# A change to a kernel

A Trainium2 kernel in raw Bass. Each change is traced through the code before it is run; then its result is given, and at the end why.

## The inputs

From the reference program:

~~~python
kernel_name = 'mk_gnn_resnorm_d4_gnn_r64_2c5da3'
~~~

The reference program's inputs, by name, type and shape:

~~~text
x: float32 [50000, 160]
src: int32 [25000]
dst: int32 [25000]
edge_attr_16: float32 [25000, 16]
edge_attr_4: float32 [25000, 4]
edge_attr_8: float32 [25000, 8]
node_vec1: float32 [50000, 1]
L0_gnn_Wfc1: float32 [16, 64]
L0_gnn_Wfc2: float32 [64, 192]
L0_gnn_Wsc0: float32 [64, 64]
L0_gnn_Wsc1: float32 [32, 32]
L0_gnn_Wl1_0: float32 [64, 64]
L0_gnn_Wl1_1: float32 [32, 32]
L0_gnn_Wl2_s: float32 [96, 64]
L0_gnn_Wl2_v: float32 [96, 32]
L0_gnn_Wa: float32 [96, 1]
L1_gnn_gamma_s: float32 [64]
L1_gnn_beta_s: float32 [64]
L1_gnn_gamma_v: float32 [32]
L1_gnn_Ws_src: float32 [64, 64]
L1_gnn_Wv_src: float32 [32, 32]
L1_gnn_Ws_dst: float32 [64, 64]
L1_gnn_Wv_dst: float32 [32, 32]
L1_gnn_W_rbf: float32 [16, 224]
L1_gnn_W_alpha: float32 [96, 64]
L1_gnn_alpha_dot: float32 [1, 4, 16]
L1_gnn_Ws_val: float32 [96, 64]
L1_gnn_Wv_val: float32 [128, 32]
L1_gnn_Wg: float32 [64, 32]
L1_gnn_w2_ss: float32 [64]
L1_gnn_w2_sv: float32 [64]
L1_gnn_w2_vs: float32 [32]
L1_gnn_w2_vv0: float32 [32]
L1_gnn_w2_vv1: float32 [32]
L1_gnn_Ws_vlin: float32 [96, 64]
L1_gnn_Wv_vlin: float32 [128, 32]
L1_gnn_Wps: float32 [64, 64]
L1_gnn_Wpv: float32 [32, 32]
L2_gnn_W1_s: float32 [64, 64]
L2_gnn_W1_v: float32 [32, 32]
L2_gnn_fc_w1: float32 [8, 64]
L2_gnn_fc_b1: float32 [64]
L2_gnn_fc_w2: float32 [64, 192]
L2_gnn_fc_b2: float32 [192]
L2_gnn_W2_s: float32 [96, 96]
L2_gnn_W2_v: float32 [96, 32]
L2_gnn_Wsc_s: float32 [64, 96]
L2_gnn_Wsc_v: float32 [32, 32]
L3_gnn_sc_w0: float32 [64, 64]
L3_gnn_sc_w1: float32 [32, 32]
L3_gnn_lin1_w0: float32 [64, 64]
L3_gnn_lin1_w1: float32 [32, 32]
L3_gnn_fc_w1: float32 [8, 64]
L3_gnn_fc_w2: float32 [64, 192]
L3_gnn_lin2_w0: float32 [96, 64]
L3_gnn_lin2_w1: float32 [96, 32]
L3_gnn_lin3_w: float32 [96, 1]
~~~

## The kernel

This version passes the check below. Parts that the changes do not touch are left out, as marked.

~~~python
import concourse.bass as bass
from concourse import mybir
from contextlib import ExitStack
import math
N = 50000
E = 25000
D = 160
CS, CV = 64, 32
TILE = 128
T = 4
GE = TILE * T
NG = -(-E // GE)
NG += NG % 2
EP = NG * GE
NC = -(-N // GE)
AW = 192
NB = 4
# ... lines 18 to 25 left out
R3, R8, R32, R96 = 3 ** -0.5, 1 / 8, 32 ** -0.5, 96 ** -0.5
# ... lines 27 to 35 left out
SM = dict(b1=0, b2=1, gamma_s=3, gamma_v=4, beta=5, ss=6, sv=7, vs=8, vv0=9, vv1=10)
NSMALL = 11
R2 = 2 ** -0.5
ATT = dict(MS=(1.0, "gamma_s"), M1=(1.0, "gamma_v"), M2=(1.0, "gamma_v"),
           B1=(1.0, None), B2=(1.0, None), C=(1.0, None), D=(1.0, None), F=(1.0, None), G=(1.0, None),
           A1=(1.0, None), A2=(R3, None),
           WG=(1.0, None), V0=(1.0, None), V1=(1.0, None), VC=(1.0, None), VF=(R2, None), VG=(-R2, None),
           US=(0.5, "ss"), UV=(0.5, "sv"), HD=(0.5 * R3, "vv0"), H0=(0.5, "vs"),
           HF=(0.5 * R2, "vv1"), HG=(-0.5 * R2, "vv1"), PS=(1.0, None), PV=(1.0, None), S64=(1.0, None), S96=(1.0, None))
ATT_BLOCKS = list(ATT)
NW1 = len(ATT_BLOCKS)
ORDER = [("NT0", 2, "nt_copied", 3, 1), ("NT1", 2, "nt_copied", 3, 2), ("NT2", 2, "nt_copied", 3, 3),
         ("MS", 2, "m_copied", 2, 1), ("MV", 2, "m_copied", 2, 2),
         ("AV", 3, "leaky", 1, 1), ("VV", 3, "gated", 1, 1), ("GT", 3, "gate_t", 1, 1),
         ("XS", 4, "hx_s", 1, 1), ("XV", 4, "hx_v", 1, 1), ("GS", 4, "scan_s", 1, 1), ("GV", 4, "scan_v", 1, 1),
         ("B1", 2, "prods", 6, 1), ("B2", 2, "prods", 6, 2), ("C", 2, "prods", 6, 3),
         ("D", 2, "prods", 6, 4), ("F", 2, "prods", 6, 5), ("G", 2, "prods", 6, 6),
         ("PS", 4, "p_copied", 2, 1), ("PV", 4, "p_copied", 2, 2),
# ... lines 54 to 59 stand in the diff
def steps(eng, count, body, lead=6, lag=3):
    for s in range(lead):
        body(s, s % 2)
    with eng.Fori(lead, count - 1, 2) as s:
        body(s, 0)
        body(s + 1, 1)
    for s in range(count, count + lag):
        body(s, s % 2)
def gnn_kernel(nc, t, out, layers=4):
    ctx = ExitStack()
    with ctx:
        def sb(name, shape, dt=fp32, scope=ctx):
            return scope.enter_context(nc.sbuf_tensor(name, shape, dt))
        def sems(prefix, names):
            return {n: ctx.enter_context(nc.semaphore(f"{prefix}_{n}")) for n in names.split()}
        x_table = [t["x"]] + [nc.dram_tensor(f"x_layer{l}", (N, D), fp32).ap() for l in (1, 2, 3)] + [out]
        if layers < 4:
            x_table[layers] = out
        agg_table = nc.dram_tensor("aggregates", (N, AW), fp32).ap()
        weights = sb("weights", [128, len(BLOCKS), 128])
# ... lines 80 to 85 stand in the diff
        ones_row = sb("ones_row", [1, GE])
        src_i = sb("src_index", [128, EP // TILE], i32)
        dst_i = sb("dst_index", [128, EP // TILE], i32)
        last_i = sb("last_index", [128, EP // TILE], i32)
        y_col = sb("sh_columns", [128, EP // TILE, 4])
        ya_col = sb("sh_times_attr", [128, EP // TILE, 4])
        a_src = sb("attr_of_src", [128, EP // TILE])
        goes_on = sb("segment_goes_on", [128, EP], u8)
        def V(name):
            return wl1[:, ATT_BLOCKS.index(name), :]
        def W(layer, name):
            return weights[:, BLOCKS.index((layer, name)), :]
# ... lines 98 to 105 stand in the diff
        sum_s = sb("running_scalars", [96, 2, GE])
        sum_v = sb("running_vectors", [96, 2, GE])
        agg_out = sb("agg_out", [128, 2, T, AW])
        with ExitStack() as part:
            gathered_d = sb("gathered_dst", [128, 2, T, D], scope=part)
            idx_dst = sb("gather_index_dst", [128, 2, T], i32, scope=part)
# ... lines 112 to 143 left out
            ex = heads("exp_a", [GE])
            den = heads("denominator", [2, GE])
            rden = heads("reciprocal_denominator", [GE])
        with ExitStack() as part:
            row_i = sb("dst_rows", [128, 2, GE + 1], i32, scope=part)
            attr_t = sb("edge_attr_rows", [16, 2, GE], scope=part)
# ... lines 150 to 155 stand in the diff
        with ExitStack() as part:
            x_in = sb("x_chunk", [128, NB, T, D + 1], scope=part)
# ... lines 158 to 165 stand in the diff
            res = sb("residual", [128, NB, T, D], scope=part)
            stats = sb("ln_stats", [128, 2, T, 6], scope=part)
            mv = sb("ln_mean_var", [128, NB, T, 2], scope=part)
            var_eps = sb("ln_var_eps", [128, 2, T], scope=part)
            rstd = sb("ln_rstd", [128, NB, T], scope=part)
            neg_mean = sb("ln_minus_mean", [128, 2, T], scope=part)
            shift = sb("ln_minus_mean_rstd", [128, NB, T], scope=part)
            turn = sb("angle_turns", [128, 2, 2, T], scope=part)
            turn_k = sb("angle_whole_turns", [128, 2, 2, T], scope=part)
            trig = sb("cos_sin", [128, 2, 2, T], scope=part)
            turned = sb("cos_sin_times_attr", [128, 2, 2, T], scope=part)
        psum = ctx.enter_context(nc.psum_tensor("psum", [128, 8, GE], fp32))
# ... lines 178 to 184 stand in the diff
        EDGE = {0: conv_sems, 2: conv_sems, 3: conv_sems}
        EDGE[1] = sems("edge1", "a_less_max agg aggr applied applied_v av_mm beta av_read back carried carry decay den "
                                "den_e eps ex gate_t gated gather0 gather1 gs_mm gt_mm gv_mm hs hs_mm hv hv_mm "
                                "hx_s hx_v index index_used leaky m_copied maxed ms ms_mm mv_mm neg gamma nt "
# ... lines 189 to 196 stand in the diff
                return {}
            n = {name: NG for name in conv_sems}
            n.update(gather0=32 * NG, gather1=32 * NG, scatter0=32 * NG, scatter1=32 * NG, attr0=16 * NG, attr1=16 * NG)
            if l:
                n.update(ya=0, aprod=0, fact=0)
            return n
        def chunks_of(b):
            return len(range(b, NC, NB))
        def node_counts(l):
            n = {name: NC for name in node_sems}
# ... lines 207 to 214 stand in the diff
        base = {}
        def begin(l):
            base.clear()
            for group, counts in ((conv_sems, edge_counts), (node_sems, node_counts)):
                for name, sem in group.items():
                    base[sem.name] = sum(counts(k).get(name, 0) for k in range(l))
        def wait(eng, sem, value):
            if not isinstance(value, int) or value > 0:
                eng.wait_ge(sem, value + base.get(sem.name, 0))
        def at(sem, value):
            return value + base.get(sem.name, 0)
        def held(eng, value, sem=None):
            eng.lower_val(value + (base.get(sem.name, 0) if sem is not None else 0))
            return value
        block = ctx.enter_context(nc.Block())
        def apart(eng):
            eng.wait_ge(P["consts"], 3)
        def apart_from(eng, value):
            held(eng, value)
            apart(eng)
        def setup_sync(eng):
# ... lines 236 to 241 stand in the diff
            eng.dma_start(y_col[:, :, :].rearrange("p t c -> p (t c)"), t["sh_cols"]).then_inc(P["cols_in"], 16)
            def row(s, par):
                if live(s, 0, NG):
                    if not isinstance(s, int) or s >= 2:
                        held(eng, s - 1)
                        apart(eng)
                        wait(eng, P["rows_done"], s - 1)
                    eng.dma_start(row_i[:, par, :],
                                  t["dst_row"][0:1, bass.ds(s * GE, GE + 1)].to_broadcast([128, GE + 1]))\
                       .then_inc(P["rows_in1"] if par else P["rows_in0"], 16)
            steps(eng, NG, row, lag=0)
        def setup_tensor(eng):
            eng.wait_ge(P["weights_in"], 32)
            eng.wait_ge(P["small_in"], 16)
            eng.matmul(bank(0)[:, 0:1], V("MS"), small[:, SM["beta"]:SM["beta"] + 1], start=True, stop=True)\
               .then_inc(P["beta"], 1)
            eng.wait_ge(P["scaled1"], n_scaled1)
            eng.wait_ge(P["consts"], 3)
            eng.matmul(bank(3)[:, 0:1], V("US"), ones_col[:, :], start=True, stop=True)
            eng.matmul(bank(4)[:, 0:1], V("UV"), ones_col[:, :], start=True, stop=True).then_inc(P["beta"], 1)
        def setup_gpsimd(eng):
            eng.memset(ones_col[:, :], 1.0).then_inc(P["consts"], 1)
# ... lines 264 to 269 stand in the diff
                              base=0, pattern=[[-1, 128]], channel_multiplier=1).then_inc(P["ident"], 1)
        def setup_scalar(eng):
            eng.wait_ge(P["zeroed"], 1)
            zeros = agg_out[:, :, :, :].rearrange("p a t c -> p (a t c)")
            rows = 8 * TILE
            for c in range(N // rows):
                eng.dma_start(agg_table[c * rows:(c + 1) * rows, :].rearrange("(p j) c -> p (j c)", p=128),
                              zeros).then_inc(P["table_zeroed"], 16)
            left = N - N // rows * rows
            eng.dma_start(agg_table[N - left:N, :].rearrange("(p j) c -> p (j c)", j=8), zeros[0:left // 8, :])\
               .then_inc(P["table_zeroed"], 16)
        table_zeroed = 16 * (N // (8 * TILE) + 1)
        def setup_vector(eng):
            eng.wait_ge(P["weights_in"], 32)
            n = 0
            for layer, name in BLOCKS:
                scale = CONV[layer]["scale"][name]
                if scale != 1.0:
                    eng.tensor_scalar(W(layer, name), W(layer, name), scale, None, ALU.mult).then_inc(P["scaled"], 1)
                    n += 1
            eng.wait_ge(P["small_in"], 16)
            eng.wait_ge(P["beta"], 1)
            for name, (scale, col) in ATT.items():
                if col:
                    eng.tensor_scalar(V(name), V(name), scale, small[:, SM[col]:SM[col] + 1], ALU.mult, ALU.mult)\
                       .then_inc(P["scaled1"], 1)
                elif scale != 1.0:
                    eng.tensor_scalar(V(name), V(name), scale, None, ALU.mult).then_inc(P["scaled1"], 1)
            eng.tensor_copy(bias[:, 0:1], bank(0)[:, 0:1])
# ... lines 299 to 304 stand in the diff
            eng.wait_ge(P["eq"], 1)
            eng.scalar_tensor_tensor(out=last_i[:, :], in0=same, scalar=BIG, in1=dst_i[:, :],
                                     op0=ALU.mult, op1=ALU.add).then_inc(P["last"], 1)
            eng.wait_ge(P["last"], 1)
            eng.tensor_scalar(dst_i[:, :], dst_i[:, :], float(N - 1), None, ALU.min).then_inc(P["clamp"], 1)
            def row(s, par):
                if live(s, 0, NG):
                    sem = P["rows_in1"] if par else P["rows_in0"]
                    wait(eng, sem, (s - par) * 8 + 16)
                    eng.tensor_tensor(goes_on[:, bass.ds(s * GE, GE)], row_i[:, par, 1:GE + 1], row_i[:, par, 0:GE],
                                      ALU.is_equal).then_inc(P["rows_done"], 1)
            steps(eng, NG, row, lag=0)
        n_scaled1 = sum(v != (1.0, None) for v in ATT.values())
        n_scaled = sum(CONV[l]["scale"][b] != 1.0 for l, b in BLOCKS)
        TA, TB, H, OS, OV2, OV3, E1, E2 = range(8)
        W1, W2, R0 = TA, TB, OS
        def edge_sync(eng, l):
# ... lines 322 to 325 left out
            def step(s, par):
                if live(s, 0, NG):
# ... lines 328 to 333 left out
                    eng.dma_start(attr_t[0:K, par, :], t[f"attr{K}"][:, bass.ds(s * GE, GE)]).then_inc(sem, 16)
                    eng.dma_start(y_rows[:, par, :], t["sh_big"][96:192, bass.ds(s * GE, GE)]).then_inc(sem, 16)
            steps(eng, NG, step, lag=0)
        def edge_gpsimd(eng, l):
# ... lines 338 to 345 left out
            def step(s, par):
                held(eng, N - 1)
                if live(s, 0, NG):
# ... lines 349 to 353 left out
                    eng.tensor_copy(idx_src[:, par, :], src_i[:, bass.ds(g * T, T)]).then_inc(S["index"], 1)
# ... lines 355 to 358 left out
                    eng.wait_ge(S["index"], at(S["index"], now))
# ... lines 360 to 363 left out
                if live(s, 3, NG):
# ... lines 365 to 367 left out
                    if isinstance(g, int) and g == 0 and l == 0:
                        eng.wait_ge(P["table_zeroed"], table_zeroed)
                    read, now = held(eng, (g - q) * 32, sem), held(eng, g + 1, S["agg"])
                    apart(eng)
                    wait(eng, sem, read)
                    eng.tensor_copy(idx_last[:, q, :], last_i[:, bass.ds(g * T, T)]).then_inc(S["index_used"], 1)
# ... lines 374 to 381 left out
        def edge_scalar(eng, l):
# ... lines 383 to 385 left out
            ns = {0: 64, 2: 96, 3: 64}[l]
            y = y_col if l == 2 else ya_col
            if l == 2:
                eng.wait_ge(P["small_in"], 16)
            def step(s, par):
# ... lines 391 to 400 left out
                if live(s, 1, NG):
# ... lines 402 to 405 left out
                    eng.activation(xt2[:, :], bank(TB), ACT.Copy).then_inc(S["xt_copied"], 1)
# ... lines 407 to 419 left out
                if live(s, 2, NG) and l:
# ... lines 421 to 425 left out
                    rows = agg_out[:, par]
# ... lines 427 to 433 left out
        def edge_tensor(eng, l):
# ... lines 435 to 437 left out
            if l == 0:
                eng.wait_ge(P["scaled"], n_scaled)
                eng.wait_ge(P["ident"], 1)
                eng.wait_ge(P["consts"], 3)
            def step(s, par):
# ... lines 443 to 468 left out
                if live(s, 1, NG):
                    g = s - 1
                    eng.wait_ge(S["hidden"], at(S["hidden"], g + 1))
                    eng.wait_ge(S["xt_copied"], at(S["xt_copied"], g + 1))
                    eng.matmul(bank(W1), W(l, "W1")[0:64, :], hid[:, :], start=True, stop=True)
                    eng.matmul(bank(W2), W(l, "W2")[0:64, :], hid[:, :], start=True, stop=True).then_inc(S["w_mm"], 1)
                    wait(eng, S["products"], g)
                    eng.matmul(bank(E1), W(l, "E1"), xt1[:, :], start=True, stop=True)
                    eng.matmul(bank(E2), W(l, "E2"), xt2[:, :], start=True, stop=True).then_inc(S["e_mm"], 1)
# ... lines 478 to 488 left out
        def edge_vector(eng, l):
# ... lines 490 to 496 left out
            def step(s, par):
                if live(s, 0, NG):
# ... lines 499 to 501 left out
                    if l == 0:
                        a = gathered[:, par, :, D:D + 1]
                        eng.tensor_copy(a_src[:, tiles].unsqueeze(2), a).then_inc(S["aprod"], 1)
# ... lines 505 to 509 left out
                    if l == 2:
                        eng.tensor_copy(scaled[:, par, :, 0:64], gathered[:, par, :, 0:64]).then_inc(S["xa"], 1)
# ... lines 512 to 521 left out
                    eng.tensor_reduce(scaled[:, par, :, 224:256], prod4, AX.X, ALU.add).then_inc(S["xq"], 1)
                if live(s, 2, NG):
                    g = s - 2
                    cols = bass.ds(g * GE, GE)
# ... lines 526 to 531 left out
                    eng.tensor_tensor_scan(sum_s[0:rows_s, par, :], goes_on[0:rows_s, cols], bank(OS, rows_s),
                                           0.0 if first else sum_s[0:rows_s, 1 - par, GE - 1:GE],
                                           ALU.mult, ALU.add).then_inc(S["scan_s"], 1)
                    eng.wait_ge(S["vec_y"], at(S["vec_y"], g + 1))
                    wait(eng, S["scan_v"], g)
                    eng.tensor_tensor(vec_m[:, :], vec_y[:, :], bank(OV3, 96), ALU.add).then_inc(S["vec_m"], 1)
                    eng.wait_ge(S["vec_m"], at(S["vec_m"], g + 1))
                    eng.tensor_tensor_scan(sum_v[:, par, :], goes_on[0:96, cols], vec_m[:, :],
                                           0.0 if first else sum_v[:, 1 - par, GE - 1:GE],
                                           ALU.mult, ALU.add).then_inc(S["scan_v"], 1)
# ... lines 542 to 548 left out
                if live(s, 2, NG) and l == 0:
# ... lines 550 to 553 left out
                    if isinstance(g, int) and g == 0:
                        eng.wait_ge(P["table_zeroed"], table_zeroed)
                    r = psum[:, R0:R0 + 2, :].rearrange("p a (b c) -> p (a b) c", c=256)
                    f = fact[:, par]
                    eng.reciprocal(f[:, 0, :].unsqueeze(2), r[:, :, 65:66]).then_inc(S["fact"], 1)
# ... lines 559 to 564 left out
                    rows = agg_out[:, par]
# ... lines 566 to 585 left out
        def pbank(name, rows=128):
# ... lines 587 to 589 left out
        def attn_sync(eng):
            S = EDGE[1]
            stored(eng, 0)
            def step(s, par):
                if live(s, 0, NG):
                    cols = bass.ds(s * GE, GE)
# ... lines 596 to 608 left out
        def attn_gpsimd(eng):
            S = EDGE[1]
            stored(eng, 0)
            def step(s, par):
                held(eng, N - 1)
                if live(s, 1, NG):
                    g, q = s - 1, 1 - par
                    eng.wait_ge(S["eps"], at(S["eps"], 2 * g + 2))
                    eng.tensor_tensor(ln_r[:, q].rearrange("p a b c -> p (a b c)"),
                                      ln_var[:, q].rearrange("p a b c -> p (a b c)"), minus_half[:, :], ALU.pow)\
                       .then_inc(S["rstd"], 1)
                if live(s, 0, NG):
# ... lines 621 to 625 left out
                    eng.tensor_copy(idx_src[:, par, :], src_i[:, bass.ds(g * T, T)]).then_inc(S["index"], 1)
                    apart(eng)
                    wait(eng, S["applied_v"], before)
                    wait(eng, S["applied"], before)
                    eng.wait_ge(S["index"], at(S["index"], now))
# ... lines 631 to 650 left out
        def attn_scalar(eng):
            S = EDGE[1]
            eng.wait_ge(P["bias"], 1)
            def step(s, par):
# ... lines 655 to 665 left out
                if live(s, 3, NG):
# ... lines 667 to 672 left out
                    eng.activation(lk, pbank("AV", 64), ACT.Copy, scale=0.2).then_inc(S["av_read"], 1)
                    eng.wait_ge(S["gt_mm"], at(S["gt_mm"], g + 1))
                    wait(eng, S["gated"], g)
                    eng.activation(gt[:, :], pbank("GT", 96), ACT.Tanh, scale=0.5).then_inc(S["gate_t"], 1)
                if live(s, 1, NG):
                    g, q = s - 1, 1 - par
                    eng.wait_ge(S["rstd"], at(S["rstd"], g + 1))
# ... lines 680 to 685 left out
                if live(s, 4, NG):
# ... lines 687 to 689 left out
                    eng.activation(us[:, :], pbank("PS", 64), ACT.Copy).then_inc(S["p_copied"], 1)
                    eng.wait_ge(S["p_mm"], at(S["p_mm"], 2 * g + 2))
                    eng.activation(uv[:, :], pbank("PV", 96), ACT.Copy).then_inc(S["p_copied"], 1)
# ... lines 693 to 700 left out
                if live(s, 4, NG):
# ... lines 702 to 704 left out
                    rows = agg_out[:, par]
# ... lines 706 to 710 left out
        def attn_tensor(eng):
# ... lines 712 to 717 left out
            def step(s, par):
                A, B, C = live(s, 2, NG), live(s, 3, NG), live(s, 4, NG)
                a, b_, c = s - 2, s - 3, s - 4
                if A:
                    apart(eng)
                    eng.wait_ge(S["applied"], at(S["applied"], a + 1))
# ... lines 724 to 801 left out
        def attn_vector(eng):
# ... lines 803 to 805 left out
            def step(s, par):
                if live(s, 4, NG):
# ... lines 808 to 810 left out
                    eng.tensor_tensor(h_s[:, :], xs_y[:, :], pbank("HS", 64), ALU.add).then_inc(S["hs"], 1)
                    eng.wait_ge(S["hv_mm"], at(S["hv_mm"], g + 1))
                    eng.wait_ge(S["uv_y"], at(S["uv_y"], g + 1))
                    eng.tensor_tensor(h_v[:, :], xv_y[:, :], pbank("HV", 96), ALU.add).then_inc(S["hv"], 1)
# ... lines 815 to 819 left out
                if live(s, 4, NG):
# ... lines 821 to 825 left out
                    eng.tensor_tensor_scan(den[:, par, :], dec, ex, 0.0 if first else den[:, 1 - par, GE - 1:GE],
                                           ALU.mult, ALU.add).then_inc(S["den"], 1)
                    eng.wait_ge(S["den"], at(S["den"], g + 1))
                    eng.tensor_scalar(rden, den[:, par, :], 1e-16, None, ALU.add).then_inc(S["den_e"], 1)
# ... lines 830 to 836 left out
                if live(s, 1, NG):
# ... lines 838 to 843 left out
                    op.then_inc(S["stats"], 1)
                    apart_from(eng, g + 1)
                    eng.wait_ge(S["stats"], at(S["stats"], g + 1))
# ... lines 847 to 850 left out
                    op.then_inc(S["aggr"], 1)
                    eng.wait_ge(S["aggr"], at(S["aggr"], g + 1))
                    wait(eng, S["rstd"], g - 1)
                    eng.tensor_scalar(ln_var[:, q, :, :, 0], ln_mv[:, q, :, :, 0, 1], EPS, None, ALU.add)\
                       .then_inc(S["eps"], 1)
# ... lines 856 to 858 left out
                    eng.tensor_tensor(ln_sq[:, :, :], ln_sq[:, :, :], ln_mv[:, q, :, :, 1, 1], ALU.add).then_inc(S["ms"], 1)
                    eng.wait_ge(S["ms"], at(S["ms"], g + 1))
                    eng.tensor_scalar(ln_var[:, q, :, :, 1], ln_sq[:, :, :], 3.0, EPS, ALU.mult, ALU.add)\
                       .then_inc(S["eps"], 1)
# ... lines 863 to 866 left out
                if live(s, 3, NG):
# ... lines 868 to 871 left out
                    eng.scalar_tensor_tensor(out=vg[:, :], in0=gt[:, :], scalar=1.0, in1=pbank("VV", 96),
                                             op0=ALU.add, op1=ALU.mult).then_inc(S["gated"], 1)
                    eng.wait_ge(S["gated"], at(S["gated"], g + 1))
# ... lines 875 to 907 left out
                if live(s, 1, NG):
                    g, q = s - 1, 1 - par
                    eng.wait_ge(S["rstd"], at(S["rstd"], g + 1))
# ... lines 911 to 916 left out
                    op.then_inc(S["applied"], 1)
                if live(s, 3, NG):
# ... lines 919 to 926 left out
                    eng.tensor_tensor_scan(a_max[:, q, 1:GE + 1], neg[:, :], pbank("US", 68)[64:68, :], a_max[:, q, 0:1],
                                           ALU.add, ALU.max).then_inc(S["maxed"], 1)
                    eng.wait_ge(S["maxed"], at(S["maxed"], g + 1))
                    wait(eng, S["decay"], g)
                    eng.tensor_tensor(carried[:, :], a_max[:, q, 0:GE], neg[:, :], ALU.add).then_inc(S["carried"], 1)
# ... lines 932 to 936 left out
                if live(s, 3, NG):
                    g, q = s - 3, 1 - par
                    eng.wait_ge(S["a_less_max"], at(S["a_less_max"], g + 1))
                    eng.scalar_tensor_tensor(out=xs_y[:, :], in0=pbank("US", 64), scalar=bias[0:64, 1:2],
                                             in1=y_big[0:64, q, 0, :], op0=ALU.add, op1=ALU.mult).then_inc(S["us_y"], 1)
                    eng.wait_ge(S["uv_mm"], at(S["uv_mm"], g + 1))
                    eng.scalar_tensor_tensor(out=xv_y[:, :], in0=pbank("UV", 96), scalar=bias[0:96, 2:3],
                                             in1=y_big[:, q, 1, :], op0=ALU.add, op1=ALU.mult).then_inc(S["uv_y"], 1)
# ... lines 945 to 954 left out
        TURN, USE = 2, 3
        def summed(l):
            return 4 if l == 2 else 3
# ... lines 958 to 967 left out
        def loaded(l, c, b):
            return (c - b) * (16 // NB) * loads[l] + 16 * loads[l]
        def node_sync(eng, l):
            S = NODE[l]
            def step(s, par):
                if live(s, 0, NC):
                    c = s
                    sem = S[f"load{par}"]
# ... lines 976 to 978 left out
                    wait(eng, S["res"], c - 3)
                    if l != 1:
                        wait(eng, S["transposed"], c - 3)
                    rows = bass.ds(chunk(c), GE)
                    if l == 0:
                        eng.dma_start(x_in[:, par, :, :].rearrange("p j c -> p (j c)"),
                                      x_table[0][rows, :].rearrange("(p j) c -> p (j c)", j=T)).then_inc(sem, 16)
# ... lines 986 to 988 left out
                    eng.dma_start(agg_in[:, par, :, 0:agg_cols[l]],
                                  agg_table[rows, 0:agg_cols[l]].rearrange("(p j) c -> p j c", j=T)).then_inc(sem, 16)
                lag = summed(l) + 3
                if live(s, lag, NC):
                    c, b = s - lag, (par - lag) % NB
                    held(eng, c + 1, S["applied"])
                    apart(eng)
                    eng.wait_ge(S["applied"], at(S["applied"], c + 1))
                    if isinstance(c, int) and c == NC - 1:
                        wait(eng, S[f"store{(NC - 2) % NB}"], 16 * chunks_of((NC - 2) % NB))
                    eng.dma_start(x_table[l + 1][bass.ds(chunk(c), GE), :].rearrange("(p j) c -> p (j c)", j=T),
                                  y_out[:, b, :, :].rearrange("p j c -> p (j c)")).then_inc(S[f"store{b}"], 16)
            scattered(eng, l)
            if l in (0, 3):
                eng.dma_start(attr_all[:, :], t["node_attr"]).then_inc(P["attr_in"], 16)
            node_steps(eng, step)
        def node_tensor(eng, l):
# ... lines 1006 to 1012 stand in the diff
                    value = held(eng, loaded(l, c, buf), S[f"load{buf}"])
                    before = held(eng, c - 1, S["xt_copied"])
                    apart(eng)
# ... lines 1016 to 1044 stand in the diff
                    wait(eng, S["half"], c - 1)
                    eng.activation(trig[:, q], turn[:, q], ACT.Sin, scale=6.283185).then_inc(S["trig"], 1)
# ... lines 1047 to 1053 stand in the diff
                lag = summed(l) + 2
                if live(s, lag, NC):
                    c, buf = s - lag, (par - lag) % NB
                    eng.wait_ge(S["shift"], at(S["shift"], c + 1))
                    wait(eng, S[f"store{buf}"], (c - buf) * (16 // NB))
                    for b in range(T):
                        op = eng.activation(y_out[:, buf, b, :], res[:, buf, b, :], ACT.Identity,
                                            bias=shift[:, buf, b:b + 1], scale=rstd[:, buf, b:b + 1])
                    op.then_inc(S["applied"], 1)
            node_steps(eng, step)
        def node_gpsimd(eng, l):
            S = NODE[l]
            def step(s, par):
                lag = summed(l) + 1
                if live(s, lag, NC):
                    c, buf, q = s - lag, (par - lag) % NB, (par - lag) % 2
                    eng.wait_ge(S["eps"], at(S["eps"], c + 1))
                    wait(eng, S["applied"], c - 3)
                    eng.tensor_tensor(rstd[:, buf, :], var_eps[:, q, :], minus_half[:, 0:T], ALU.pow)\
                       .then_inc(S["rstd"], 1)
                    eng.wait_ge(S["rstd"], at(S["rstd"], c + 1))
                    eng.wait_ge(S["neg_mean"], at(S["neg_mean"], c + 1))
                    eng.tensor_tensor(shift[:, buf, :], neg_mean[:, q, :], rstd[:, buf, :], ALU.mult)\
                       .then_inc(S["shift"], 1)
                if live(s, TURN - 1, NC) and l == 3:
                    c, buf, q = s - TURN + 1, (par - TURN + 1) % NB, (par - TURN + 1) % 2
                    wait(eng, S[f"load{buf}"], loaded(l, c, buf))
                    wait(eng, S["trig"], c - 1)
                    eng.tensor_tensor(turn[:, q, 1, :].unsqueeze(2), agg_in[:, buf, :, D:D + 1],
                                      attr_all[:, bass.ds(c * T, T)].unsqueeze(2), ALU.mult).then_inc(S["turn"], 1)
                    held(eng, 5 * c + 1, S["turn"])
                    apart(eng)
                    eng.wait_ge(S["turn"], at(S["turn"], 5 * c + 1))
                    eng.tensor_scalar(turn[:, q, 1, :], turn[:, q, 1, :], 0.1 / (2 * math.pi), None, ALU.mult)\
                       .then_inc(S["turn"], 1)
                    held(eng, 5 * c + 2, S["turn"])
                    apart(eng)
                    eng.wait_ge(S["turn"], at(S["turn"], 5 * c + 2))
                    eng.tensor_scalar(turn[:, q, 0, :], turn[:, q, 1, :], 0.25, None, ALU.add).then_inc(S["turn"], 1)
                    held(eng, 5 * c + 3, S["turn"])
                    apart(eng)
                    eng.wait_ge(S["turn"], at(S["turn"], 5 * c + 3))
                    eng.tensor_scalar(turn_k[:, q], turn[:, q], MAGIC, MAGIC, ALU.add, ALU.subtract)\
# ... lines 1097 to 1129 stand in the diff
                    eng.scalar_tensor_tensor(out=res[:, buf], in0=x_in[:, buf, :, 0:D], scalar=2.0,
                                             in1=agg_in[:, buf, :, 0:D], op0=ALU.mult, op1=ALU.add)\
# ... lines 1132 to 1161 stand in the diff
                    held(eng, c + 1, S["stats"])
                    apart(eng)
                    eng.wait_ge(S["stats"], at(S["stats"], c + 1))
# ... lines 1165 to 1180 stand in the diff
                    wait(eng, S["rstd"], c - 1)
                    wait(eng, S["shift"], c - 1)
                    eng.tensor_scalar(var_eps[:, q, :].unsqueeze(2), mv[:, buf, :, 1:2], EPS, None, ALU.add)\
# ... lines 1184 to 1191 stand in the diff
                    for b in range(T):
                        op = eng.bn_stats(stats[:, q, b, :], res[:, buf, b, :])
                    op.then_inc(S["stats"], 1)
            if l in (0, 3):
                eng.wait_ge(P["attr_in"], 16 if l == 0 else 32)
            node_steps(eng, step)
# ... lines 1198 to 1260 left out
    for layer, n in names.items():
# ... lines 1262 to 1295 left out
def packed_weights_1(w):
# ... lines 1297 to 1301 left out
    def spread(name, a, rows, shift=0):
# ... lines 1303 to 1310 left out
    for m in range(3):
        put("M1")[m:96:3, 32 * m:32 * m + 32] = g["Wv_src"]
        put("M2")[m:96:3, 32 * m:32 * m + 32] = g["Wv_dst"]
        cols = slice(32 * m, 32 * m + 32)
        put("C")[0:16, cols] = rbf[:, 128:160]
        put("D")[16 * (1 + m):16 * (2 + m), cols] = rbf[:, 160:192]
        for name, shift in (("F", 1), ("G", 2)):
# ... lines 1318 to 1411 left out
~~~

## The check

Each version is built for the chip and then run in the instruction-level simulator with its race detector on. The run must end, and the outputs must be finite and agree with the reference within bounds. A version can fail by a data race, a semaphore race, a deadlock, NaN or inf, wrong values, a read of memory that it has not written, or a refusal by the build. The simulator fills memory that was never written with NaN and refuses most reads of bytes that still belong to an earlier tile. The race detector takes semaphore waits and drains, with what follows from them, as order. Queue order serves between TensorE's matmuls and transposes, except in the row-tile case below; on another engine it does not order a compute instruction's write after an earlier compute instruction's read, whatever the distance. It also counts as data races, when nothing orders them, two engines on one PSUM bank and 32-partition quadrant, reads included; two matmuls from different row tiles of one tiling mode into one bank and quadrant; and two Pool instructions in which different Q7 cores both read or both write the same 16 partitions, the cores being counted from each operand's start partition. A wait on an engine's compute instruction covers its earlier compute instructions. Most reads of SBUF or PSUM bytes last written under another tensor's name are refused, padding included.

## Change 1, to the kernel above

~~~diff
--- before.py
+++ after.py
@@ -54,6 +54,7 @@
          ("US", 3, "us_y", 1, 1), ("UV", 3, "uv_y", 1, 1), ("R0", 4, "agg", 1, 1), ("R1", 4, "agg", 1, 1)] + 2 * [
          ("-", 0, "", 0, 0)] + [("HS", 3, "hs", 1, 1), ("HV", 3, "hv", 1, 1)]
 NAMES = [o[0] for o in ORDER]
+SELF = {0: 64, 2: 96, 3: 64}
 BLOCKS = [(layer, name) for layer in CONV for name in CONV[layer]["scale"]]
 def live(s, lag, count):
     return 0 <= s - lag < count if isinstance(s, int) else True
@@ -80,6 +81,8 @@
         wl1 = sb("weights_layer1", [128, NW1, 128])
         small = sb("small_columns", [128, NSMALL])
         ident = sb("identity", [128, 128])
+        self_w = sb("self_weights", [128, len(SELF), 192])
+        tail_w = sb("self_weights_tail", [128, len(SELF), 2, 192])
         bias = sb("layer1_biases", [128, 3])
         minus_half = sb("minus_half", [128, 4 * T])
         ones_col = sb("ones_column", [128, 1])
@@ -98,8 +101,6 @@
         gathered = sb("gathered", [128, 2, T, D + 1])
         idx_src = sb("gather_index", [128, 2, T], i32)
         idx_last = sb("scatter_index", [128, 2, T], i32)
-        xt1 = sb("scaled_x_T1", [128, GE])
-        xt2 = sb("scaled_x_T2", [128, GE])
         vec_y = sb("vector_times_y", [96, GE])
         vec_m = sb("vector_message", [96, GE])
         fact = sb("mean_and_alpha", [128, 2, 3, T])
@@ -150,6 +151,8 @@
             y_rows = sb("sh_rows", [96, 2, GE], scope=part)
             scaled = sb("scaled_x", [128, 2, T, 256], scope=part)
             xq_prod = sb("x1_times_y", [128, T, 96], scope=part)
+            xt1 = sb("scaled_x_T1", [128, GE], scope=part)
+            xt2 = sb("scaled_x_T2", [128, GE], scope=part)
             hid = sb("hidden", [64, GE], scope=part)
             w_sb = sb("edge_weights", [128, 2, GE], scope=part)
             prod = sb("products", [128, 2, GE], scope=part)
@@ -158,8 +161,9 @@
             agg_in = sb("agg_chunk", [128, NB, T, AW], scope=part)
             attr_all = sb("node_attr", [128, NC * T], scope=part)
             y_out = sb("y_chunk", [128, NB, T, D], scope=part)
-            nt_s = sb("x_scalars_T", [64, 2, GE], scope=part)
-            nt_v = sb("x_vectors_T", [96, 2, GE], scope=part)
+            attr_sq = sb("node_attr_squared", [128, NC * T], scope=part)
+            x_tail = sb("x_last_columns", [128, 2, TILE], scope=part)
+            x_t = sb("x_chunk_T", [128, 2, (T + 1) * TILE], scope=part)
             mid = sb("node_mid", [128, 2, T, AW], scope=part)
             feat = sb("node_features", [128, 2, T, D], scope=part)
             gate = sb("node_gates", [128, 2, T, CV], scope=part)
@@ -178,7 +182,7 @@
         def bank(b, rows=128):
             return psum[0:rows, b, :]
         P = sems("setup", "attr_in beta bias clamp cols_in consts eq ident ident0 idx_in last rows_done rows_in0 "
-                          "rows_in1 scaled scaled1 small_in table_zeroed weights_in zeroed")
+                          "rows_in1 scaled scaled1 attr_sq self_in self_ready self_zeroed small_in table_zeroed weights_in zeroed")
         conv_sems = sems("edge", "agg aprod aprod_v attr0 attr1 back e_mm fact gather0 gather1 hidden hidden_mm "
                                  "index index_used products proj scan_s scan_v scatter0 scatter1 transposed vec_m "
                                  "vec_y w_copied w_mm xa xq xs_act xt_copied ya")
@@ -189,8 +193,9 @@
                                 "nt_copied p_copied p_mm prods rden rest rows0 rows1 rstd val scan_s scan_v "
                                 "scatter0 scatter1 square stats step us_mm us_y uv_mm uv_y vv_mm vy w_mm xs_mm "
                                 "xv_mm ys0 ys1 z")
-        node_sems = sems("node", "act aggr applied eps feat half load0 load1 load2 load3 mid neg_mean res rstd shift stats "
-                                 "store0 store1 store2 store3 transposed trig turn u_mm xt_copied")
+        node_sems = sems("node", "act aggr agg_scaled agg_x applied eps feat gated half load0 load1 load2 load3 mid "
+                                 "neg_mean res rstd shift stats store0 store1 store2 store3 tail transposed trig turn u_mm "
+                                 "u_scaled xt_copied")
         NODE = {l: node_sems for l in range(4)}
         def edge_counts(l):
             if l == 1:
@@ -207,8 +212,11 @@
             for b in range(NB):
                 n.update({f"load{b}": 16 * loads[l] * chunks_of(b), f"store{b}": 16 * chunks_of(b)})
             if l == 1:
-                n.update(mid=0, transposed=0, xt_copied=0, u_mm=0)
-            n.update(act=NC, feat=NC) if l == 2 else n.update(act=0, feat=0)
+                n.update(tail=0, transposed=0, xt_copied=0, u_mm=0)
+            n.update(act=NC, gated=NC, mid=NC) if l == 2 else n.update(act=0, gated=0, mid=0)
+            n.update(feat=0)
+            if l not in (0, 3):
+                n.update(agg_scaled=0, agg_x=0, u_scaled=0)
             n.update(turn=5 * NC, trig=NC, half=NC) if l == 3 else n.update(turn=0, trig=0, half=0)
             return n
         loads = {0: 2, 1: 2, 2: 2, 3: 2}
@@ -236,6 +244,14 @@
             eng.dma_start(weights[:, :, :].rearrange("p b c -> p (b c)"), t["weights"]).then_inc(P["weights_in"], 16)
             eng.dma_start(wl1[:, :, :].rearrange("p b c -> p (b c)"), t["weights1"]).then_inc(P["weights_in"], 16)
             eng.dma_start(small[:, :], t["small"]).then_inc(P["small_in"], 16)
+            eng.wait_ge(P["self_zeroed"], 2)
+            for k, (layer, ns) in enumerate(SELF.items()):
+                ss, sv = BLOCKS.index((layer, "SS")) * 128, BLOCKS.index((layer, "SV")) * 128
+                eng.dma_start(self_w[0:64, k, 0:ns], t["weights"][0:64, ss:ss + ns]).then_inc(P["self_in"], 16)
+                eng.dma_start(self_w[64:128, k, ns:ns + 96], t["weights"][0:64, sv:sv + 96]).then_inc(P["self_in"], 16)
+                for b in range(T):
+                    eng.dma_start(tail_w[32 * b:32 * b + 32, k, b // 2, 96 * (b % 2):96 * (b % 2) + 96],
+                                  t["weights"][64:96, sv:sv + 96]).then_inc(P["self_in"], 16)
             eng.dma_start(src_i[:, :], t["src"]).then_inc(P["idx_in"], 16)
             eng.dma_start(dst_i[:, :], t["dst"]).then_inc(P["idx_in"], 16)
             eng.dma_start(last_i[:, :], t["dst_next"]).then_inc(P["idx_in"], 16)
@@ -264,6 +280,8 @@
             eng.memset(ident[:, :], 0.0).then_inc(P["ident0"], 1)
             eng.memset(ones_row[:, :], 1.0).then_inc(P["consts"], 1)
             eng.memset(minus_half[:, :], -0.5).then_inc(P["consts"], 1)
+            eng.memset(self_w[:, :, :], 0.0).then_inc(P["self_zeroed"], 1)
+            eng.memset(tail_w[:, :, :, :], 0.0).then_inc(P["self_zeroed"], 1)
             eng.memset(agg_out[:, :, :, :], 0.0).then_inc(P["zeroed"], 1)
             eng.wait_ge(P["ident0"], 1)
             eng.affine_select(out=ident[:, :], in_=ident[:, :], compare_op=ALU.not_equal, fill=1.0,
@@ -299,6 +317,13 @@
             eng.wait_ge(P["beta"], 2)
             eng.tensor_copy(bias[:, 1:2], bank(3)[:, 0:1])
             eng.tensor_copy(bias[:, 2:3], bank(4)[:, 0:1]).then_inc(P["bias"], 1)
+            eng.wait_ge(P["self_in"], 16 * (T + 2) * len(SELF))
+            eng.tensor_scalar(tail_w[:, :, :, :], tail_w[:, :, :, :], R32, None, ALU.mult).then_inc(P["self_ready"], 1)
+            for k, ns in enumerate(SELF.values()):
+                eng.tensor_scalar(self_w[:, k, 0:ns], self_w[:, k, 0:ns], R8, None, ALU.mult)\
+                   .then_inc(P["self_ready"], 1)
+                eng.tensor_scalar(self_w[:, k, ns:ns + 96], self_w[:, k, ns:ns + 96], R32, None, ALU.mult)\
+                   .then_inc(P["self_ready"], 1)
             eng.wait_ge(P["idx_in"], 48)
             same = xq_prod[:, :, :].rearrange("p t c -> p (t c)")[:, 0:EP // TILE]
             eng.tensor_tensor(same, last_i[:, :], dst_i[:, :], ALU.is_equal).then_inc(P["eq"], 1)
@@ -1006,7 +1031,9 @@
             if l == 1:
                 return
             S = NODE[l]
-            ns = {0: 64, 2: 96, 3: 64}[l]
+            k, ns = list(SELF).index(l), SELF[l]
+            if l == 0:
+                eng.wait_ge(P["self_ready"], 2 * len(SELF) + 1)
             def step(s, par):
                 if live(s, TURN, NC):
                     c, buf, q = s - TURN, (par - TURN) % NB, (par - TURN) % 2
@@ -1016,29 +1043,40 @@
                     eng.wait_ge(S[f"load{buf}"], at(S[f"load{buf}"], value))
                     wait(eng, S["xt_copied"], before)
                     for b in range(T):
-                        eng.transpose(psum[0:64, q, b * 128:b * 128 + 128], x_in[:, buf, b, 0:64], ident[:, :])
-                        op = eng.transpose(psum[0:96, 2 + q, b * 128:b * 128 + 128], x_in[:, buf, b, 64:D], ident[:, :])
-                    op.then_inc(S["transposed"], 1)
+                        eng.transpose(psum[:, 2 * q, b * 128:b * 128 + 128], x_in[:, buf, b, 0:128], ident[:, :])
+                    eng.wait_ge(S["tail"], at(S["tail"], c + 1))
+                    eng.transpose(psum[:, 2 * q + 1, 0:128], x_tail[:, q, :], ident[:, :])\
+                       .then_inc(S["transposed"], 1)
                 if live(s, USE, NC):
                     c, q = s - USE, (par - USE) % 2
                     eng.wait_ge(S["xt_copied"], at(S["xt_copied"], c + 1))
-                    wait(eng, S["mid"], c - 1)
-                    for b in range(T):
-                        o = psum[:, 4 + 2 * q + b // 2, (b % 2) * 256:(b % 2) * 256 + 256]
-                        cols = slice(b * 128, b * 128 + 128)
-                        eng.matmul(o[:, 0:ns], nt_s[:, q, cols], W(l, "SS")[0:64, 0:ns], start=True, stop=True)
-                        op = eng.matmul(o[:, ns:ns + 96], nt_v[:, q, cols], W(l, "SV")[0:96, 0:96], start=True, stop=True)
+                    wait(eng, S["mid"] if l == 2 else S["u_scaled"], c - 1)
+                    for half in range(2):
+                        o = psum[:, 4 + 2 * q + half, :].rearrange("p (b c) -> p b c", b=2)
+                        for b in range(2):
+                            eng.matmul(o[:, b, 0:ns + 96], x_t[:, q, (2 * half + b) * 128:(2 * half + b) * 128 + 128],
+                                       self_w[:, k, 0:ns + 96], start=b == 0, stop=False)
+                        op = eng.matmul(o[:, :, ns:ns + 96], x_t[:, q, T * 128:],
+                                        tail_w[:, k, half, :].rearrange("p (b c) -> p b c", b=2),
+                                        start=False, stop=True)
                     op.then_inc(S["u_mm"], 1)
             node_steps(eng, step)
         def node_scalar(eng, l):
             S = NODE[l]
             def step(s, par):
+                if l != 1 and live(s, TURN - 1, NC):
+                    c, buf, q = s - TURN + 1, (par - TURN + 1) % NB, (par - TURN + 1) % 2
+                    wait(eng, S[f"load{buf}"], loaded(l, c, buf))
+                    wait(eng, S["transposed"], c - 1)
+                    eng.activation(x_tail[:, q, :].rearrange("p (t c) -> p t c", t=T), x_in[:, buf, :, 128:D], ACT.Copy)\
+                       .then_inc(S["tail"], 1)
                 if l != 1 and live(s, TURN, NC):
                     c, q = s - TURN, (par - TURN) % 2
                     eng.wait_ge(S["transposed"], at(S["transposed"], c + 1))
                     wait(eng, S["u_mm"], c - 1)
-                    eng.activation(nt_s[:, q, :], psum[0:64, q, :], ACT.Copy)
-                    eng.activation(nt_v[:, q, :], psum[0:96, 2 + q, :], ACT.Copy).then_inc(S["xt_copied"], 1)
+                    eng.activation(x_t[:, q, :],
+                                   psum[:, 2 * q:2 * q + 2, :].rearrange("p a c -> p (a c)")[:, 0:(T + 1) * TILE], ACT.Copy)\
+                       .then_inc(S["xt_copied"], 1)
                 if live(s, TURN, NC) and l == 3:
                     c, q = s - TURN, (par - TURN) % 2
                     eng.wait_ge(S["turn"], at(S["turn"], 5 * c + 5))
@@ -1047,7 +1085,7 @@
                 if live(s, USE, NC) and l == 2:
                     c, q = s - USE, (par - USE) % 2
                     eng.wait_ge(S["mid"], at(S["mid"], c + 1))
-                    wait(eng, S["feat"], c - 1)
+                    wait(eng, S["gated"], c - 1)
                     wait(eng, S["res"], c - 1)
                     eng.activation(feat[:, q, :, 0:64], mid[:, q, :, 0:64], ACT.Silu)
                     eng.activation(gate[:, q, :, :], mid[:, q, :, 64:96], ACT.Silu).then_inc(S["act"], 1)
@@ -1097,33 +1135,61 @@
                        .then_inc(S["turn"], 1)
                     eng.wait_ge(S["turn"], at(S["turn"], 5 * c + 4))
                     eng.tensor_tensor(turn[:, q], turn[:, q], turn_k[:, q], ALU.subtract).then_inc(S["turn"], 1)
+                if live(s, TURN, NC) and l in (0, 3):
+                    c, buf, q = s - TURN, (par - TURN) % NB, (par - TURN) % 2
+                    held(eng, loaded(l, c, buf), S[f"load{buf}"])
+                    held(eng, c - 1, S["u_scaled"])
+                    held(eng, c * T)
+                    apart(eng)
+                    wait(eng, S[f"load{buf}"], loaded(l, c, buf))
+                    if l == 3:
+                        eng.wait_ge(S["trig"], at(S["trig"], c + 1))
+                        wait(eng, S["u_scaled"], c - 1)
+                        eng.tensor_tensor(turned[:, q], trig[:, q],
+                                          attr_all[:, bass.ds(c * T, T)].unsqueeze(1).to_broadcast([128, 2, T]), ALU.mult)\
+                           .then_inc(S["half"], 1)
+                        eng.wait_ge(S["half"], at(S["half"], c + 1))
+                        by = turned[:, q, 1, :]
+                    else:
+                        by = attr_sq[:, bass.ds(c * T, T)]
+                    rows = agg_in[:, buf, :, 0:D]
+                    eng.tensor_tensor(rows, rows, by.unsqueeze(2).to_broadcast([128, T, D]), ALU.mult)\
+                       .then_inc(S["agg_scaled"], 1)
+                    eng.wait_ge(S["agg_scaled"], at(S["agg_scaled"], c + 1))
+                    eng.tensor_tensor(rows, rows, x_in[:, buf, :, 0:D], ALU.add).then_inc(S["agg_x"], 1)
+                if live(s, summed(l), NC) and l == 2:
+                    c, q = s - summed(l), (par - summed(l)) % 2
+                    eng.wait_ge(S["act"], at(S["act"], c + 1))
+                    eng.tensor_tensor(feat[:, q, :, 64:D].rearrange("p t (v m) -> p t v m", m=3),
+                                      mid[:, q, :, 96:AW].rearrange("p t (v m) -> p t v m", m=3),
+                                      gate[:, q, :, :].unsqueeze(3).to_broadcast([128, T, CV, 3]), ALU.mult)\
+                       .then_inc(S["gated"], 1)
             if l == 0:
                 eng.wait_ge(P["consts"], 3)
+                eng.wait_ge(P["attr_in"], 16)
+                eng.tensor_tensor(attr_sq[:, :], attr_all[:, :], attr_all[:, :], ALU.mult).then_inc(P["attr_sq"], 1)
+                eng.wait_ge(P["attr_sq"], 1)
             if l == 3:
                 eng.wait_ge(P["attr_in"], 32)
             node_steps(eng, step)
         def node_vector(eng, l):
             S = NODE[l]
-            def first_half(c, buf, q):
+            def scaled_u(c, buf, q):
                 u = psum[:, 4 + 2 * q:6 + 2 * q, :].rearrange("p a (b c) -> p (a b) c", c=256)
                 eng.wait_ge(S["u_mm"], at(S["u_mm"], c + 1))
                 if l == 2:
                     wait(eng, S[f"load{buf}"], loaded(l, c, buf))
+                    wait(eng, S["gated"], c - 1)
                     eng.tensor_tensor(mid[:, q], agg_in[:, buf], u[:, :, 0:AW], ALU.add).then_inc(S["mid"], 1)
                     return
                 if l == 3:
                     eng.wait_ge(S["half"], at(S["half"], c + 1))
-                for b in range(T):
-                    if l == 0:
-                        op = eng.scalar_tensor_tensor(out=mid[:, q, b, 0:D], in0=agg_in[:, buf, b, 0:D],
-                                                      scalar=attr_all[:, bass.ds(c * T + b, 1)], in1=u[:, b, 0:D],
-                                                      op0=ALU.mult, op1=ALU.add)
-                    else:
-                        op = eng.scalar_tensor_tensor(out=mid[:, q, b, 0:D], in0=u[:, b, 0:D],
-                                                      scalar=turned[:, q, 0, b:b + 1], in1=x_in[:, buf, b, 0:D],
-                                                      op0=ALU.mult, op1=ALU.add)
-                op.then_inc(S["mid"], 1)
-            def second_half(c, buf, q):
+                    by = turned[:, q, 0, :]
+                else:
+                    by = attr_all[:, bass.ds(c * T, T)]
+                eng.tensor_tensor(mid[:, q, :, 0:D], u[:, :, 0:D], by.unsqueeze(2).to_broadcast([128, T, D]), ALU.mult)\
+                   .then_inc(S["u_scaled"], 1)
+            def residual(c, buf, q):
                 wait(eng, S["applied"], c - 3)
                 if l == 1:
                     wait(eng, S[f"load{buf}"], loaded(l, c, buf))
@@ -1132,30 +1198,17 @@
                        .then_inc(S["res"], 1)
                     return
                 if l == 2:
-                    eng.wait_ge(S["feat"], at(S["feat"], c + 1))
+                    eng.wait_ge(S["act"], at(S["act"], c + 1))
+                    eng.wait_ge(S["gated"], at(S["gated"], c + 1))
                     eng.scalar_tensor_tensor(out=res[:, buf], in0=x_in[:, buf, :, 0:D], scalar=2.0, in1=feat[:, q],
                                              op0=ALU.mult, op1=ALU.add).then_inc(S["res"], 1)
                     return
-                eng.wait_ge(S["mid"], at(S["mid"], c + 1))
-                for b in range(T):
-                    if l == 0:
-                        op = eng.scalar_tensor_tensor(out=res[:, buf, b, :], in0=mid[:, q, b, 0:D],
-                                                      scalar=attr_all[:, bass.ds(c * T + b, 1)], in1=x_in[:, buf, b, 0:D],
-                                                      op0=ALU.mult, op1=ALU.add)
-                    else:
-                        op = eng.scalar_tensor_tensor(out=res[:, buf, b, :], in0=agg_in[:, buf, b, 0:D],
-                                                      scalar=turned[:, q, 1, b:b + 1], in1=mid[:, q, b, 0:D],
-                                                      op0=ALU.mult, op1=ALU.add)
-                op.then_inc(S["res"], 1)
+                eng.wait_ge(S["u_scaled"], at(S["u_scaled"], c + 1))
+                eng.wait_ge(S["agg_x"], at(S["agg_x"], c + 1))
+                eng.tensor_tensor(res[:, buf], mid[:, q, :, 0:D], agg_in[:, buf, :, 0:D], ALU.add).then_inc(S["res"], 1)
             def step(s, par):
-                if l == 3 and live(s, USE, NC):
-                    c, buf, q = s - USE, (par - USE) % NB, (par - USE) % 2
-                    eng.wait_ge(S["trig"], at(S["trig"], c + 1))
-                    wait(eng, S[f"load{buf}"], loaded(l, c, buf))
-                    eng.tensor_tensor(turned[:, q], trig[:, q], attr_all[:, bass.ds(c * T, T)].unsqueeze(1).to_broadcast([128, 2, T]),
-                                      ALU.mult).then_inc(S["half"], 1)
                 if l != 1 and live(s, USE, NC):
-                    first_half(s - USE, (par - USE) % NB, (par - USE) % 2)
+                    scaled_u(s - USE, (par - USE) % NB, (par - USE) % 2)
                 lag = summed(l) + 1
                 if live(s, lag, NC):
                     c, buf, q = s - lag, (par - lag) % NB, (par - lag) % 2
@@ -1165,16 +1218,8 @@
                     for b in range(T):
                         op = eng.bn_aggr(mv[:, buf, b, :], stats[:, q, b, :])
                     op.then_inc(S["aggr"], 1)
-                if l == 2 and live(s, summed(l), NC):
-                    c, q = s - summed(l), (par - summed(l)) % 2
-                    eng.wait_ge(S["act"], at(S["act"], c + 1))
-                    for b in range(T):
-                        op = eng.tensor_tensor(feat[:, q, b, 64:D].rearrange("p (v m) -> p v m", m=3),
-                                               mid[:, q, b, 96:AW].rearrange("p (v m) -> p v m", m=3),
-                                               gate[:, q, b, :].unsqueeze(2).to_broadcast([128, CV, 3]), ALU.mult)
-                    op.then_inc(S["feat"], 1)
-                if l != 2 and live(s, summed(l), NC):
-                    second_half(s - summed(l), (par - summed(l)) % NB, (par - summed(l)) % 2)
+                if live(s, summed(l), NC):
+                    residual(s - summed(l), (par - summed(l)) % NB, (par - summed(l)) % 2)
                 if live(s, lag, NC):
                     c, buf, q = s - lag, (par - lag) % NB, (par - lag) % 2
                     eng.wait_ge(S["aggr"], at(S["aggr"], c + 1))
@@ -1184,8 +1229,6 @@
                        .then_inc(S["eps"], 1)
                     eng.tensor_scalar(neg_mean[:, q, :].unsqueeze(2), mv[:, buf, :, 0:1], -1.0, None, ALU.mult)\
                        .then_inc(S["neg_mean"], 1)
-                if l == 2 and live(s, summed(l), NC):
-                    second_half(s - summed(l), (par - summed(l)) % NB, (par - summed(l)) % 2)
                 if live(s, summed(l), NC):
                     c, buf, q = s - summed(l), (par - summed(l)) % NB, (par - summed(l)) % 2
                     eng.wait_ge(S["res"], at(S["res"], c + 1))
~~~

### Trace

1. Hunks in order.
 - `SELF` dict added: ns 64/96/64.
 - `self_w` [128,3,192] and `tail_w` [128,3,2,192] added, global.
 - `xt1`, `xt2` moved from global scope into the edge `part`.
 - Node scope: `nt_s`, `nt_v` out; `attr_sq`, `x_tail`, `x_t` in.
 - Semaphores: P gains attr_sq, self_in, self_ready, self_zeroed. Node gains agg_scaled, agg_x, gated, tail, u_scaled.
 - `node_counts` altered for the new names.
 - Setup sync: weight DMAs. Setup gpsimd: two memsets. Setup vector: seven scalings.
 - node_tensor: transposes into banks 2q and 2q+1, three matmuls per bank in 4+2q and 5+2q.
 - node_scalar: tail copy, one two-bank copy, `act` waits on gated.
 - node_gpsimd: turned, agg_scaled and agg_x for l in (0,3); gated for l=2; attr_sq.
 - node_vector: `scaled_u`, `residual`; feat product removed; for l=2 the residual moves ahead of the eps block.

2. Setup counts. Each layer issues 2+4 DMAs, so 3*6*16 = 288 = `16 * (T + 2) * len(SELF)`. The DMAs wait `self_zeroed` 2, met by two memsets on gpsimd with no wait before them. self_ready gets 1+6 = 7 = `2 * len(SELF) + 1`. The scaled regions are disjoint. `consts` still gets exactly 3. This closes.

3. Matmul algebra. Partitions 0:64 of `x_t` carry scalars and 64:128 the first 64 vector columns. `self_w` holds SS rows in columns 0:ns and SV rows 0:64 in ns:ns+96. The tail transpose puts tile b's columns 128:160 at partitions 32b:32b+32, and `tail_w` has SV rows 64:96 there, in half b//2, column block b%2. Zeros cover the rest. Shapes agree: o is [128,2,256] and o[:, :, ns:ns+96] is [128,2,96]. The CONV scales for SS and SV are left out, so R8 and R32 are not verified against them.

4. Do the start flags lose a partial sum? In one bank b=0 has start=True, clearing the bank's written-bits. b=1 with start=False finds clear bits at columns 256 and up and overwrites. The tail matmul finds bits set at both blocks and adds. The Trainium skill's PSUM page describes this first_mm idiom with disjoint columns. No later start falls in that bank before the read. Closed.

5. PSUM reuse. Transposes of chunk c wait `xt_copied` c-1, so chunk c-2 has left banks 2q and 2q+1. The matmuls wait u_scaled (mid for l=2) c-1, so chunk c-2 has been read from banks 4+2q and 5+2q. The ACT read spans 640 fp32, bank 2q plus 128 of 2q+1, all written by the five transposes. The advanced-details page allows one instruction to read several PSUM banks. Closed.

6. x_tail and x_t. The x_tail write waits `transposed` c-1; the x_t write waits `u_mm` c-1; both are read behind tail and xt_copied. Reload of x_in waits res and transposed of c-4; the tail read precedes transposed and agg_x precedes res. Closed.

7. Space. The node scope replaces 8192 bytes by 1568+1024+5120 = 7712. Global changes by +2304+4608-4096 = +2816. The edge scope gains 4096. The total cannot be formed from the printed lines.

8. Node layers 0 and 3. The old layer 0 is (agg*a+u)*a+x; the new is agg*a²+x+u*a, equal. Layer 3: agg*turned1 + x + u*turned0, equal. `turned[:, q]` is rewritten after u_scaled c-1 and after the gpsimd's own waited agg_scaled. mid is rewritten at step c+3, while the residual of c-2 ran at step c+1 and was followed by `eng.wait_ge(S["res"], ...)` on the same engine. Closed.

9. Circular wait in layers 0 and 3? Vector at step s runs scaled_u(s-3), needing half for s-3, which gpsimd made at step s-1. Then residual(s-3) needs agg_x for s-3, made at gpsimd step s-1. Gpsimd at step s waits eps for s-4, which vector issues in step s after that residual. Nothing of gpsimd step s is needed first, so no cycle. Scalar's trig for s-2 needs turn from gpsimd step s-1. Closed.

10. Semaphore bases. mid and act count only in l=2, as gated does; u_scaled and agg_* count in 0 and 3; tail in 0, 2 and 3. These match the code. So for l=2 each wait sees only this layer's increments, and eps has no surplus.

11. Circular wait in layer 2? Here `summed(l)` is 4 and lag is 5. Gpsimd step s begins with `eng.wait_ge(S["eps"], at(S["eps"], c + 1))` for c = s-5, and only at the end of the step issues gated for c = s-4. Vector step s runs mid(s-3), aggr(s-5), then `residual(s - summed(l), ...)`, which waits `eng.wait_ge(S["gated"], at(S["gated"], c + 1))` with c = s-4, and only afterwards issues `.then_inc(S["eps"], 1)` for s-5.

12. By hand. Step 4: gpsimd's rstd block is not live (4 < 5); it waits act ≥ 1 and makes gated = 1. Vector mid(1) waits gated 0; residual(0) needs gated ≥ 1, met; res and stats for chunk 0 follow. Step 5, gpsimd: rstd block live with c=0, waiting eps ≥ 1 (plus base), with gated still 1. Step 5, vector: mid(2) needs gated ≥ 1, met; aggr(0) proceeds; residual(1) needs gated ≥ 2 and stops. eps of chunk 0 stands behind it in vector's program. Gpsimd cannot reach gated of chunk 1 until eps ≥ 1. Each waits for the other.

13. Is there another source or a bypass? The printed eps increment of the node phase is the single one in node_vector, and gated is incremented only in node_gpsimd. Each engine handles its waits in program order. The old code had the vector engine make feat itself and placed the l=2 second half after the eps block; the removed trailing block `if l == 2 and live(s, summed(l), NC)` is what kept eps ahead. The cycle does not depend on timing.

14. Remaining places. xt1 and xt2 in the edge scope overlap agg_in, attr_all and y_out of the node scope. Their writes follow gathers of the stored table, and the node loads follow the scatters. The helper bodies are left out, but the printed call `scattered` sits there. The l=2 reuse of feat and gate is ordered by act, res and gated.

15. Weighing. No build fault or race follows from the printed lines in setup or layer 0. The layer 2 node phase is met on every schedule and stops at step 5 with vector on gated ≥ 2 and gpsimd on eps ≥ 1. The forecast is a hang.

Verdict before the run: it deadlocks (chance of passing: 3 in 100).

### Result

The version deadlocked.

~~~text
DeadlockException: Deadlock detected!
simulate(): machine quiescent with 13 timeline(s) still parked — deadlock:
  Core 0: DVE waits for PL, PL waits for DVE.
  The program has branches, so an instruction said to be still to come may never run.
  Core 0: DVE is stuck at I-11915 (TensorScalarPtr, kernel.py:1203): node_gated (Sem230) is 1 and must be >= 2. PL I-2860 (TensorTensor, kernel.py:1163) would add 1, but comes 3 instructions after I-2855, where PL is stuck; 12 more instructions would add to it.
  Core 0: PL is stuck at I-2855 (TensorTensor, kernel.py:1110): node_eps (Sem228) is 196 and must be >= 197. DVE I-11917 (TensorScalarPtr, kernel.py:1228) would add 1, but comes 1 instruction after I-11915, wher
~~~

## Trying a fix

Step 12 found it. DVE's I-11915 is `residual` of chunk 1, seeing `node_gated` 1 of 2; PL's I-2855 is `rstd` of chunk 0, seeing `node_eps` 196 (2 × 98, the base) of 197. I-11917 must precede I-11915. The message is cut at "wher".

~~~diff
--- before.py
+++ after.py
@@ -1219,5 +1219,5 @@
                         op = eng.bn_aggr(mv[:, buf, b, :], stats[:, q, b, :])
                     op.then_inc(S["aggr"], 1)
-                if live(s, summed(l), NC):
+                if l != 2 and live(s, summed(l), NC):
                     residual(s - summed(l), (par - summed(l)) % NB, (par - summed(l)) % 2)
                 if live(s, lag, NC):
@@ -1230,4 +1230,6 @@
                     eng.tensor_scalar(neg_mean[:, q, :].unsqueeze(2), mv[:, buf, :, 0:1], -1.0, None, ALU.mult)\
                        .then_inc(S["neg_mean"], 1)
+                if l == 2 and live(s, summed(l), NC):
+                    residual(s - summed(l), (par - summed(l)) % NB, (par - summed(l)) % 2)
                 if live(s, summed(l), NC):
                     c, buf, q = s - summed(l), (par - summed(l)) % NB, (par - summed(l)) % 2
~~~

In layer 2, `eps` of chunk s-5 now precedes the wait for `gated` of s-4. It needs only `stats` from step s-1 and older `rstd` and `shift`, so GpSimd passes its first block and issues `gated`. No count or buffer changes; `act`, `gated` and `res` still order `mid`, `feat` and `gate`. What remains is the unrun layer 3, and the unseen CONV scales behind `R8` and `R32`, which could give wrong values. Passing is likely. Chance of passing: 86 in 100.

The patched version passed the check.

The pass confirms the cycle and, within the check, the space and values left open; the patched version was not run on a chip. The patch cures the fault, adds no semaphore wait and keeps `gated` on Pool; it gives up only the earlier layer-2 residual.

"must precede" is too strong: moving the `gated` block ahead of Pool's rstd block would also do. "needs only" omits `aggr` and the waits of `scaled_u(s-3)` ahead of it.

## Why change 1 failed

The deciding rule comes from the code's order and is confirmed by the message: each engine takes its instructions in program order, so an increment behind a blocked wait cannot release the engine it waits on. Before the change, Vector made `feat` itself and ran the layer-2 residual after `eps`.

A chip would hang too (not run): the debugging page names unsatisfiable semaphore waits as a cause of hangs, and these waits depend on no timing.

The trace in hindsight. The forecast of a hang was right. Step 11 found the order, step 12 decided it, and both hold. Step 3 left the CONV scales unverified, step 7 could not form the space total, and step 14 rested on the left-out bodies of `stored` and `scattered` and on an assumed overlap of the scopes. The patched version passed with all of that unchanged, which settles those doubts as far as the check goes. Step 1 lists `turned` for layers 0 and 3, but the block writes it only under `if l == 3`; nothing in the forecast rests on that. The trace named no second fault, and the run showed none.

To carry over. When a software-pipelined product moves to another engine, write out each engine's waits and increments in program order for the first step where both lags are live, and check that no two waits each stand before the increment that releases the other. An engine may wait before an increment that another engine needs, as Pool still does here with `eps` before `gated`, so long as what it waits for does not itself depend on that increment.
